# A change to a kernel

A Trainium2 kernel in raw Bass. Each change is traced through the code before it is run; then its result is given, and at the end why.

## The inputs

The reference program's inputs, by name, type and shape:

~~~text
L0_attn_x: float32 [8, 512, 512]
L0_attn_qkv_w: float32 [1536, 512]
L0_attn_qkv_norm_w: float32 [512]
L0_attn_proj_w: float32 [512, 512]
L0_attn_proj_norm_w: float32 [512]
L0_attn_norm_w: float32 [512]
L0_attn_s: float32 [16]
L0_ffn_W1: float32 [2048, 512]
L0_ffn_W2: float32 [512, 2048]
L0_ffn_W3: float32 [2048, 512]
~~~

## The kernel

This version passes the check below. Parts that the changes do not touch are left out, as marked.

~~~python
from contextlib import ExitStack
import numpy as np
import concourse.bass as bass
from concourse import mybir
ALU = mybir.AluOpType
ACT = mybir.ActivationFunctionType
AX = mybir.AxisListType
F32 = mybir.dt.float32
F16 = mybir.dt.float16
I32 = mybir.dt.int32
P = 128
EXPONENT = 0x7F800000
LN_EPS = 1e-5
RMS_EPS = float(np.finfo(np.float32).eps)
OUT_NORM_EPS = 1e-6
TINY = 1e-30
X_SCALE = 2.0 ** 11
W_SCALE = 2.0 ** 15
PRE_SCALE = 2.0 ** 14
QKV_SCALE = 2.0 ** 6
SCORE_SCALE = 2.0 ** -20
STATE_SCALE = 2.0 ** -23
def macaron_kernel(nc, x, qkv_w, qkv_norm_w, proj_w, proj_norm_w, norm_w, s, w1, w2, w3, out):
    B, T, D = x.shape
    H = w1.shape[0]
    HEADS = s.shape[0]
    HD = D // HEADS
    TT = T // P
    KT = D // P
    HT = H // P
    HG = P // HD
    GROUPS = HEADS // HG
    QKV_T = 3 * D // P
    PROJ_T = D // P
    QK_SCALE = float(HD) ** -0.5
    STAGES = 4
    FOURTHS = 4
    BUTTERFLIES = HT.bit_length() - 2
    CHUNKS = 4
    TERNS = 4
    assert (D, T, HG, QKV_T, PROJ_T, HT) == (512, 512, 4, 12, 4, 16)
    HID_SCALE = W_SCALE / D / 4
    FAST = 3
    PAIRS = HT // 2
    HALF = T // 2
    COMBOS = 7
    OUTS = 7
    ctx = ExitStack()
    with ctx:
        def sb(name, shape, dt=F32):
            return ctx.enter_context(nc.sbuf_tensor(name, shape, dt))
        def sem(name):
            return ctx.enter_context(nc.semaphore(name))
        w1t = sb("w1t", [P, 2, KT, H], F16)
        w3t = sb("w3t", [P, 2, KT, H], F16)
        w2t = sb("w2t", [P, HT, 2, D], F16)
        wqkv = sb("wqkv", [P, KT, 3 * D], F16)
        mask = sb("mask", [P, HEADS, P])
        xin = sb("xin", [P, TT, D])
        xt_whole = sb("xt", [P, KT * T])
        xt = xt_whole[:].bitcast(F16).rearrange("p (s a k t) -> p s a k t", s=2, a=2, k=KT)
        zt = sb("zt", [P, 2, KT, T], F16)
        cent = sb("cent", [P, 3, D])
        centred = cent[:, 0]
        halves = cent[:, 1:3].bitcast(F16).rearrange("p b (a d) -> p b a d", a=2)
        tern = cent[:].rearrange("p b d -> p (b d)").bitcast(F16).rearrange("p (r d) -> p r d", d=D)
        sizes = dict(x1=TT * D, hid=2 * D, gate=D, hfull=D, x2=TT * D, yt=KT * T, qs=HG * T // 2, ks=HG * T // 2,
                     kdec=(TT - 1) * P, flow=T, sc=2 * HG * P, state=(TT - 1) * HD, state_parts=(TT - 1) * HD,
                     states=HG * (TT - 1) * HD // 2)
        early_use = sizes["x1"] + sizes["hid"] + sizes["gate"] + sizes["hfull"] + KT * H + 2 * T
        late = dict(hid_f32=8 * P, streamed=2 * 3 * HALF, u_sums=2 * HALF)
        tail = dict(lam_t=GROUPS * P, junk=T, ident=P, hadamard=P, kept=2 * T)
        late_from = sum(sizes.values())
        work = sb("work", [P, max(late_from + sum(late.values()), early_use + sum(tail.values()))])
        at, offsets, start = {}, {}, 0
        for name, n in sizes.items():
            offsets[name] = start
            at[name] = work[:, start:start + n]
            start += n
        start = late_from
        for name, n in late.items():
            at[name] = work[:, start:start + n]
            start += n
        start = early_use
        for name, n in tail.items():
            at[name] = work[:, start:start + n]
            start += n
        x1 = at["x1"].rearrange("p (t d) -> p t d", t=TT)
        x2 = at["x2"].rearrange("p (t d) -> p t d", t=TT)
        yt = at["yt"].bitcast(F16).rearrange("p (s a k t) -> p s a k t", s=2, a=2, k=KT)
        hid = at["hid"].bitcast(F16).rearrange("p (b a t) -> p b a t", b=2, a=2)
        gate, hfull, flow = at["gate"], at["hfull"], at["flow"]
        plain_area = work[:, offsets["hid"]:offsets["hid"] + sizes["hid"] + sizes["gate"] + sizes["hfull"]]
        n_combos = 2 * COMBOS * P
        combos = plain_area[:, 0:n_combos].bitcast(F16).rearrange("p (b a i t) -> p b a i t", b=2, a=2, i=COMBOS)
        hid_f32 = at["hid_f32"].rearrange("p (i t) -> p i t", i=8)
        w2_sums = at["hid_f32"].rearrange("p (i d) -> p i d", i=4)
        streamed = at["streamed"].bitcast(F16).rearrange("p (b a i d) -> p b a i d", b=2, a=2, i=3)
        u_sums = at["u_sums"].rearrange("p (b d) -> p b d", b=2)
        junk = at["junk"]
        BLOCKS = 3
        qs = at["qs"].bitcast(F16).rearrange("p (h t) -> p h t", h=HG)
        ks = at["ks"].bitcast(F16).rearrange("p (h t) -> p h t", h=HG)
        wproj = at["qs"].bitcast(F16).rearrange("p (k d) -> p k d", k=KT)
        kdec = at["kdec"].bitcast(F16).rearrange("p (a e) -> p a e", a=2)
        sc = at["sc"].bitcast(F16).rearrange("p (b a h t) -> p b a h t", b=2, a=2, h=HG)
        q_parts = sb("q_parts", [P, 2, T], F16)
        k_parts = sb("k_parts", [P, 2, T], F16)
        k_turned_parts = sb("k_turned_parts", [P, 2, TT, P], F16)
        kT = sb("kT", [P, T])
        parts_dram = nc.dram_tensor("parts_dram", [2, 2, P, 2, T], F16, kind="Internal").ap()
        x1_dram = nc.dram_tensor("x1_dram", [B, P, TT, D], F32, kind="Internal").ap()
        x2_dram = nc.dram_tensor("x2_dram", [B, P, TT, D], F32, kind="Internal").ap()
        hid_dram = nc.dram_tensor("hid_dram", [HT, P, 2, T], F16, kind="Internal").ap()
        wproj_dram = nc.dram_tensor("wproj_dram", [P, KT, D], F16, kind="Internal").ap()
        w2_dram = nc.dram_tensor("w2_dram", [PAIRS, P, 2, 3, HALF], F16, kind="Internal").ap()
        norm_dram = nc.dram_tensor("norm_dram", [B, TT, P, 2 * D], F16, kind="Internal").ap()
        def rows_of(f):
            if f.n == 2 * B - 1:
                return x1
            whole = at["yt"] if f.x is yt else xt_whole[:]
            return whole.rearrange("p (t d) -> p t d", t=TT)
        def values(buffer):
            return buffer.rearrange("p t d -> p (t d)").bitcast(F16).rearrange("p (t g a e) -> p t g a e", t=TT, g=GROUPS, a=2)
        state = at["state"].rearrange("p (c e) -> p c e", c=TT - 1)
        state_parts = at["state_parts"].bitcast(F16).rearrange("p (a c e) -> p a c e", a=2, c=TT - 1)
        states = at["states"].bitcast(F16).rearrange("p (h c e) -> p h c e", h=HG, c=TT - 1)
        state_dram = nc.dram_tensor("state_dram", [2, P, 2, TT - 1, HD], F16, kind="Internal").ap()
        first = sizes["x1"] + sizes["hid"] + sizes["gate"] + sizes["hfull"]
        w2n = work[:, first:first + KT * H].rearrange("p (t h) -> p t h", t=KT)
        wst = work[:, first:first + 16 * D].rearrange("p (r d) -> p r d", r=16)
        early = w2t[:].rearrange("p j a d -> p (j a d)").bitcast(F32)
        n_stage = STAGES * 2 * D
        stage = early[:, 0:n_stage].rearrange("p (b m d) -> p b m d", b=STAGES, m=2)
        x_next = mask[:].rearrange("p h t -> p (h t)").rearrange("p (t d) -> p t d", t=TT)
        qst = x_next
        w2f = [xt_whole[:]] + [w2n[:, t, :] for t in range(KT - 1)]
        w_parts = [q_parts[:], k_parts[:]] + [v.bitcast(F16).rearrange("p (a d) -> p a d", a=2)
                                              for v in (kT[:], at["lam_t"])]
        keep = ([wqkv[:].rearrange("p k d -> p (k d)")[:, 2 * T * i:2 * T * (i + 1)] for i in range(6)]
                + [at["kept"].bitcast(F16)[:, 2 * T * i:2 * T * (i + 1)] for i in range(2)]
                + [at["x1"].bitcast(F16)[:, 2 * T * i:2 * T * (i + 1)] for i in range(4)]
                + [work[:, first + KT * H + T * i:first + KT * H + T * (i + 1)].bitcast(F16) for i in range(2)])
        w2_parts = [v.bitcast(F16).rearrange("p (j a d) -> p j a d", a=2, d=P)
                    for v in (kT[:], at["lam_t"], cent[:, 1], cent[:, 2])]
        first_hid = [v.rearrange("p (a t) -> p a t", a=2) for v in keep] + [hid[:, 0], hid[:, 1]]
        spill = [q_parts[:], k_parts[:]]
        f16_pair = [v.bitcast(F16).rearrange("p (a t) -> p a t", a=2) for v in (gate, hfull, kT[:])]
        second_hid = ([f16_pair[0], f16_pair[1], q_parts[:], k_parts[:], f16_pair[2]] + first_hid[12:16]
                      + [f16_pair[0], f16_pair[1]] + first_hid[12:16] + [f16_pair[0]])
        ident = at["ident"]
        hadamard = at["hadamard"].bitcast(F16).rearrange("p (b j) -> p b j", b=2)
        bits_p, bits_j = cent[:, 1, 0:P].bitcast(I32), cent[:, 1, P:2 * P].bitcast(I32)
        hadamard_f32 = cent[:, 0, 0:P]
        first_cent = zt[:].rearrange("p a k t -> p (a k t)").bitcast(F32).rearrange("p (t d) -> p t d", t=TT)
        lam_rev = sb("lam_rev", [P, TT - 1, HEADS])
        lam_out = sb("lam_out", [P, TT - 1, HEADS])
        lift, lower = sb("lift", [P, HEADS]), sb("lower", [P, HEADS])
        lower_col = sb("lower_col", [P, GROUPS])
        lam_T = sb("lam_T", [P, GROUPS])
        qnw_row = sb("qnw_row", [P, D])
        nw_row = sb("nw_row", [P, D])
        pw_row = sb("pw_row", [P, D])
        s_row = sb("s_row", [P, HEADS])
        s_col = sb("s_col", [P, GROUPS])
        small = k_turned_parts[:].rearrange("p a c e -> p (a c e)").bitcast(F32)
        rows = small[:, 0:64].rearrange("p (i j m) -> p i j m", i=2, j=HT)
        row_ss = small[:, 64:96].rearrange("p (j m) -> p j m", j=HT)
        row_sc = small[:, 96:128].rearrange("p (j m) -> p j m", j=HT)
        g_scale = sb("g_scale", [P, HT])
        l_scale = sb("l_scale", [P, HT])
        f2 = sb("f2", [P, HT])
        ss2 = sb("ss2", [P, KT, 4])
        tops = sb("tops", [P, 2])
        top_all = sb("top_all", [P, 2])
        ones2, top_pair = cent[0:2, 0, 0:P], cent[0:2, 0, P:P + 2]
        half = sb("half", [P, 4])
        w2_scale = sb("w2_scale", [P, 1])
        asum, asum_all = small[:, 128:144], small[:, 144:160]
        tiny = sb("tiny", [P, 16])
        ffn_unscale = sb("ffn_unscale", [P, 1])
        o_scale = sb("o_scale", [P, 1])
        proj_scale = sb("proj_scale", [P, 1])
# ... lines 184 to 192 left out
        def bank(name):
            return ctx.enter_context(nc.psum_tensor(name, [P, 512], F32))
# ... lines 195 to 201 left out
        g_ready, l_ready, d_ready = sem("g_ready"), sem("l_ready"), sem("d_ready")
        d_step = sem("d_step")
        gate_ready, hfull_ready = sem("gate_ready"), sem("hfull_ready")
# ... lines 205 to 221 left out
        hid_back = [sem(f"hid_back{j}") for j in range(HT)]
        flipped2 = [sem("flipped2_even"), sem("flipped2_odd")]
        x1_back = [sem(f"x1_back{t}") for t in range(TT)]
        k_turned, kd_f32, kd_hi, kd_lo = sem("k_turned"), sem("kd_f32"), sem("kd_hi"), sem("kd_lo")
# ... lines 226 to 249 left out
        ORDER = [("ffn1", 0), ("ffn1", 1), ("ffn1", 2), ("ffn1", 3), ("ffn2", 0), ("ffn1", 4), ("ffn2", 1), ("ffn2", 2),
                 ("ffn1", 5), ("ffn2", 3), ("ffn1", 6), ("ffn2", 4), ("ffn1", 7), ("ffn2", 5), ("ffn2", 6), ("ffn2", 7)]
        PER = 3 * HT
        def add(slots, at, steps):
            slots.setdefault(at, []).extend(steps)
        def feed_forward(n, slots):
            base = PER * (n - 2)
            which, batch = ORDER[n]
            finish = [("resid", t) for t in range(TT)]
            steps = [("begin", n)]
            for j in range(HT):
# ... lines 261 to 272 left out
                steps += slots.get(base + 3 * j + 2, [])
                if n == FAST - 1 and j >= 2 and j % 2 == 0:
                    steps += [("w2sums", j // 2 - 1)]
            if n == FAST - 1:
                steps += [("w2sums", PAIRS - 1)]
            return steps + ([("back", (batch, 0)), ("back", (batch, 1))] if which == "ffn2" else [])
        def fast_feed_forward(n, slots):
            base = PER * (n - 2)
            which, batch = ORDER[n]
            last = n == 2 * B - 1
            steps = [("begin", n)]
            for s_half in range(2):
                for p in range(PAIRS):
                    slot = base + (HT + PAIRS) * s_half + 3 * p
                    steps += [("hgate", (s_half, p)), ("w2stream", PAIRS * s_half + p)] + slots.get(slot, []) + [("hlin", (s_half, p))]
                    if which == "ffn2" and not last and p == PAIRS - 1:
                        steps += [("back", (batch, s_half))]
                    if n == FAST and s_half == 0 and p == 0:
                        steps += [("begin", n - 1), ("down", HT - 1)] + [("resid", t) for t in range(TT)] + [("begin", n)]
                    steps += [("hlow", (s_half, p, 0))] + slots.get(slot + 1, []) + [("hlow", (s_half, p, 1))]
# ... lines 293 to 296 left out
                    elif s_half:
                        steps += [("hdown", (0, PAIRS - 1)), ("hout", 0), ("resid", 0), ("resid", 1)] + slots.get(slot + 2, [])
                    elif n > FAST:
                        steps += [("begin", n - 1), ("hdown", (1, PAIRS - 1)), ("hout", 1), ("resid", 2), ("resid", 3), ("begin", n)]
                        steps += slots.get(slot + 2, [])
# ... lines 302 to 306 left out
        def norm_steps(key):
            return ([[("stat", key)], [("prep", (key, 0))]]
                    + [[("split", (key, t - 1)), ("prep", (key, t))] for t in range(1, TT)] + [[("split", (key, TT - 1))]])
        def attention_slots():
            slots, taken = {}, {}
            def norm(at, key):
                if key[0] in ("ffn1", "qkv"):
                    for t in range(TT):
                        add(slots, at - 2 + t // 2, [("rows", (key, t))])
                for i, steps in enumerate(norm_steps(key)):
                    assert at + i not in taken, (key, at + i, taken[at + i])
                    taken[at + i] = key
                    add(slots, at + i, steps)
            for b in range(B):
# ... lines 321 to 352 left out
                for t in range(TT):
                    add(slots, out_norm - 5 + t if b < B - 1 else end + 10 + t, [("rows", (("ffn2", b), t))])
                norm(out_norm, ("ffn2", b))
            add(slots, 4, [("early", 3)])
            for at, n in LATE_STORES.items():
# ... lines 358 to 364 left out
        FIRST_NORM, PERIOD, GROUP_PERIOD = -13, 78, 12
        LATE_STORES = {3: 1, 103: 3, 150: 4, 195: 5, 339: 8, 483: 11}
        SCALED = [slice(j, j + 1) for j in range(4)] + [slice(j, j + 2) for j in range(4, HT, 2)]
        def chunks_in(j):
            return 16 if j == 0 else 32 * (j // STAGES) + (16 if j % STAGES == 0 else 32)
        def gained(j):
            return 1 + next(n for n, js in enumerate(SCALED) if j < js.stop)
        def scaled(j, m):
            return gained(j) + (1 if j else m)
# ... lines 374 to 451 left out
        CHUNK_ORDER = (0, 2, 1, 3)
        SAME_HOME = {9: 0, 10: 1, 11: 5, 12: 6, 13: 7, 14: 8, 15: 9}
        SLOTS = attention_slots()
        STEPS = first_steps(SLOTS)
        for n in range(2, FAST):
            STEPS += feed_forward(n, SLOTS)
        for n in range(FAST, 2 * B):
            STEPS += fast_feed_forward(n, SLOTS)
        def bank_use(step, arg):
            if step == "v":
                return arg[1] % 2, 2
            if step in ("turn", "proj"):
                return arg[1] % 2, 1
            if step == "pv":
                return 1, 1
            return {"q": (0, 2), "k": (0, 2), "score": (0, 1), "kv": (1, 1)}.get(step)
# ... lines 468 to 485 left out
        def filled(step, arg):
            return USES[step, arg]
        def squares_before(t, scaled):
            return max(2 * t - 1, 0) if not scaled else 2 * t + (2 if t < TT - 1 else 1)
        def copied(step, arg, b):
            return COPIED[step, arg][b]
        def operand_of(n):
            return zt if n == 1 else yt if n % 2 else xt
        def token_tile(operand, t):
            if operand is zt:
                return zt[:, :, :, P * t:P * (t + 1)]
            return operand[:, t // 2, :, :, P * (t % 2):P * (t % 2 + 1)]
        def all_tokens(operand, part, k):
            return zt[:, part, k, :] if operand is zt else operand[:, :, part, k, :]
        def tiles_before(n):
            return HT * min(n, FAST) + 2 * HT * max(n - FAST, 0)
        def steps_before(n):
            return (HT - 1) * min(n, FAST) + 2 * (PAIRS - 1) * max(n - FAST, 0)
        def downs_before(n):
            return TT * min(n, FAST) + 2 * TT * max(n - FAST, 0)
        def pairs_before(n, s_half, p):
            return PAIRS * (2 * (n - FAST) + s_half) + p
        def halves_before(n, s_half):
            return 2 * (n - FAST) + s_half
        def wait_for_pair(engine, q):
            h, p = divmod(q, PAIRS)
            if p == PAIRS - 1:
                engine.wait_ge(d_ready, downs_before(FAST) + TT * (h + 1))
            else:
                engine.wait_ge(d_step, steps_before(FAST) + (PAIRS - 1) * h + p + 1)
        class FeedForward:
            def __init__(self, n):
                self.n, (self.which, self.batch), self.x = n, ORDER[n], operand_of(n)
        def norm_source(key):
            kind, b = key
            if kind == "ffn1":
                return {1: x_next, 2: x_next, 3: x1}.get(b, xin)
            return x1 if kind == "qkv" else x2
        def flips(key, t):
            return 16 * (2 * (NORM[key] - 1) + t // 2 + 1)
        def outputs_before(n):
            return sum(1 for which, _ in ORDER[:n] if which == "ffn2")
        def halves_of(n, t):
            return [slice(0, D // 2), slice(D // 2, D)] if n == 2 * B - 1 and t == TT - 1 else [slice(0, D)]
        def tokens_out(f):
            return (xin, x1) if f.which == "ffn1" else (rows_of(f), rows_of(f))
        def wait_for_rows(engine, f, s_half):
            if f.which == "ffn1":
                engine.wait_ge(x_loaded, 16 * f.batch)
                engine.wait_ge(x1_stored, 16 * f.batch)
            else:
                engine.wait_ge(x2_back[s_half], 16 * (f.batch + 1))
        def hidden(n, j):
            return first_hid[j] if n == 0 else hid[:, j % 2]
        block = ctx.enter_context(nc.Block())
        @block.sync
        def _(sp):
            def load_chunk(j):
                for m, mat in enumerate((w1, w3)):
                    sp.dma_start(stage[:, j % STAGES, m, :], mat[P * j:P * (j + 1), :]).then_inc(w_loaded[j % STAGES], 16)
            def quarter(q):
                src = qkv_w[q * D:(q + 1) * D, :] if q < 3 else proj_w
                return src.rearrange("(c p) d -> p c d", p=P)
            def load_quarter(q):
                for half in range(2):
                    rows_h = slice(2 * half, 2 * half + 2)
                    if q:
                        sp.wait_ge(q_sum, 2 * q - 1 + half)
                    sp.dma_start(qst[:, rows_h, :], quarter(q)[:, rows_h, :]).then_inc(qst_loaded[half], 16)
            def load_w2(t, half):
                cols = slice(half * H // 2, (half + 1) * H // 2)
                sp.dma_start(w2n[:, t, cols], w2[P * t:P * (t + 1), cols]).then_inc(w2_loaded[t], 16)
# ... lines 558 to 564 left out
            def operand_free(n):
                if n >= 4:
                    sp.wait_ge(l_ready, tiles_before(n - 1))
                    if ORDER[n - 2][0] == "ffn2":
                        sp.wait_ge(y_stored, 16 * outputs_before(n - 1))
            for step, arg in STEPS:
# ... lines 571 to 618 left out
                elif step == "reload":
# ... lines 620 to 630 left out
                    sp.dma_start(second_hid[j], hid_dram[j]).then_inc(hid_back[j], 16)
                elif step == "resid" and f.batch == B - 1 and f.which == "ffn2":
                    for i, cols in enumerate(halves_of(n, arg)):
                        if arg % 2:
# ... lines 635 to 638 left out
                elif step == "store" or (step == "resid" and arg == TT - 1 and n not in LATE_STORES.values()):
                    done = FeedForward(arg) if step == "store" else f
                    sp.wait_ge(res_done, TT * (done.n + 1))
                    if done.which == "ffn2":
                        sp.dma_start(out_tiles[bass.ds(done.batch * TT, TT)].rearrange("t p d -> p t d"), rows_of(done)
                                     ).then_inc(y_stored, 16)
# ... lines 645 to 661 left out
                elif step == "back":
                    batch, s_half = arg
                    if n < 2 * B - 1:
                        sp.wait_ge(l_ready, tiles_before(n) + (HT * (s_half + 1) if n >= FAST else HT))
                    sp.wait_ge(x2_stored, 16 * (batch + 1))
                    two = slice(2 * s_half, 2 * s_half + 2)
# ... lines 668 to 743 left out
                elif step == "split":
                    key, t = arg
                    sp.wait_ge(ln_lo, TT * (NORM[key] - 1) + (t + 1))
                    turned = halves[:, t % 2].rearrange("p a d -> p (a d)")
                    if key[0] == "ffn2":
                        sp.dma_start(norm_dram[key[1], t], turned).then_inc(flipped[t % 2], 16)
                    else:
# ... lines 751 to 760 left out
                elif step == "unpark":
                    batch, t = arg
                    sp.wait_ge(flipped[t % 2], flips(("ffn2", batch), t))
                    target = operand_of(ORDER.index(("ffn2", batch)))
                    operand_free(ORDER.index(("ffn2", batch)))
                    sp.dma_start_transpose(token_tile(target, t).rearrange("p a k t -> p (a k) t"), norm_dram[batch, t]
                                           ).then_inc(flipped2[batch % 2], 16)
            sp.wait_ge(y_stored, 16 * (B - 1 + TT + 1))
        @block.gpsimd
        def _(pool):
            chain = [0]
            def link(ins):
                chain[0] += 1
                ins.then_inc(pool_chain, 1)
                pool.wait_ge(pool_chain, chain[0])
# ... lines 776 to 782 left out
            for step, arg in STEPS:
# ... lines 784 to 816 left out
                elif step == "w2sums":
                    p = arg
                    pool.wait_ge(d_step, steps_before(FAST - 1) + p + 1)
                    pool.wait_ge(w2_final_lo, HT)
                    if p:
# ... lines 822 to 857 left out
        def _(act):
# ... lines 859 to 864 left out
            def sum_squares(v, out, done):
                if squares:
                    act.wait_ge(*squares[-1])
                nc.scalar.activation(junk, v, ACT.Square, accum_out=out).then_inc(done, 1)
                squares.append((done, 1 + sum(1 for d, _ in squares if d is done)))
            def square_sum(a, t, scaled):
                i = squares_before(t, scaled)
                if scaled:
                    act.wait_ge(o_scaled, TT * a + t + 1)
                if i >= 2:
                    act.wait_ge(o_stats, 2 * TT * a + i - 1)
                sums = o_squares[:, TT * scaled + t:TT * scaled + t + 1]
                nc.scalar.activation(squares_out[:, i % 2], x2[:, t, :], ACT.Square, accum_out=sums).then_inc(o_stats, 1)
            for step, arg in STEPS:
# ... lines 879 to 972 left out
                elif step == "hgate":
                    s_half, p = arg
                    done = tiles_before(n) + HT * s_half + 2 * p
                    act.wait_ge(g_ready, done + 2)
                    if n == FAST and s_half + p == 0:
                        act.wait_ge(w2_sum_lo, 2 * PAIRS)
                    for e, tile in enumerate((p, p + PAIRS)):
                        act.wait_ge(lo_ready, done if n == FAST and s_half + p == 0 else done - 1 + e)
                        nc.scalar.activation(hid_f32[:, 2 * e:2 * e + 2].rearrange("p i t -> p (i t)"),
                                             g_bank[:, HALF * e:HALF * (e + 1)], ACT.Silu,
                                             scale=g_scale[:, tile:tile + 1]).then_inc(gate_ready, 1)
                elif step == "hlin":
# ... lines 985 to 988 left out
                    else:
                        act.wait_ge(d_ready, downs_before(FAST))
                    nc.scalar.copy(combos[:, q % 2, 0, 0:COMBOS:COMBOS - 1], hid_f32[:, 1:8:6]).then_inc(hi_ready, 1)
                    act.wait_ge(hid_sums, 3 * q + 3)
                    nc.scalar.copy(combos[:, q % 2, 0, 1:COMBOS - 1], hid_f32[:, 2:7]).then_inc(hi_ready, 1)
                elif step == "hout":
                    h = halves_before(n, arg)
                    act.wait_ge(d_ready, downs_before(FAST) + 4 * h + 1)
                    if h:
                        act.wait_ge(rows_added, h)
# ... lines 999 to 1034 left out
                elif step == "v":
# ... lines 1036 to 1038 left out
                    if t == 0 and batch:
                        act.wait_ge(x2_stored, 16 * batch)
                        act.wait_ge(ln_norm, TT * (NORM["ffn2", batch - 1] + 1))
                    nc.scalar.mul(values(x2)[:, t, :, 0, :],
                                  a_bank[b][:].rearrange("p (g e) -> p g e", g=GROUPS), QKV_SCALE / X_SCALE).then_inc(a_free[b], 1)
# ... lines 1044 to 1079 left out
        def _(dve):
            chain = [0]
            def link(ins):
                chain[0] += 1
                ins.then_inc(dve_chain, 1)
                dve.wait_ge(dve_chain, chain[0])
            def power(out, in_, flip):
                if flip:
                    return nc.vector.tensor_scalar(out.bitcast(I32), in_.bitcast(I32), EXPONENT, EXPONENT,
                                                   ALU.bitwise_and, ALU.bitwise_xor)
                return nc.vector.tensor_scalar(out.bitcast(I32), in_.bitcast(I32), EXPONENT, None, ALU.bitwise_and)
            def inverse_norm(out, ss, doublings=0):
                link(nc.vector.tensor_scalar(out.bitcast(I32), ss.bitcast(I32), 24, None, ALU.logical_shift_right))
                return nc.vector.tensor_scalar(out.bitcast(I32), out.bitcast(I32), -float(1 << 23), float(189 + doublings << 23),
                                               ALU.mult, ALU.add)
            dve.wait_ge(pool_const, 2)
            for step, arg in STEPS:
# ... lines 1097 to 1257 left out
                elif step == "low":
# ... lines 1259 to 1261 left out
                    nc.vector.tensor_tensor(parts[:, 1, :], hfull, parts[:, 0, :], ALU.subtract).then_inc(lo_ready, 1)
                elif step == "resid" and n < FAST:
                    t = arg
                    dve.wait_ge(d_ready, n * TT + (t + 1))
# ... lines 1266 to 1304 left out
                elif step == "hout":
                    s_half, h = arg, halves_before(n, arg)
                    src, dst = tokens_out(f)
                    down = downs_before(FAST) + 4 * h
                    first_rows, second_rows = 2 * s_half + 1, 2 * s_half
                    p6_p1, p7, p4_p5, p2_p3 = d_bank
# ... lines 1311 to 1316 left out
                    def evict(rows, cols, bank, added):
                        nc.vector.scalar_tensor_tensor(out=dst[:, rows, cols], in0=bank[:, cols], scalar=ffn_unscale[:],
                                                       in1=added[:, rows, cols], op0=ALU.mult, op1=ALU.add).then_inc(u_done, 1)
# ... lines 1320 to 1322 left out
                    if h:
                        dve.wait_ge(res_done, TT * FAST + 2 * h)
                    nc.vector.scalar_tensor_tensor(out=u_sums[:, 1], in0=p7[:, 0:HALF], scalar=ffn_unscale[:], in1=u_sums[:, 0],
                                                   op0=ALU.mult, op1=ALU.add).then_inc(u_done, 1)
# ... lines 1327 to 1436 left out
                    nc.vector.scalar_tensor_tensor(out=k_parts[:, 1, :], in0=a_bank[b][:], scalar=QKV_SCALE / X_SCALE,
                                                   in1=k_parts[:, 0, :], op0=ALU.mult, op1=ALU.subtract).then_inc(a_free[b], 1)
                elif step == "v":
                    t = arg[1]
                    b, fill = filled(step, arg)
                    dve.wait_ge(a_ready[b], fill)
                    dve.wait_ge(a_free[b], copied(step, arg, b) + 1)
                    v = values(x2)[:, t]
                    nc.vector.scalar_tensor_tensor(out=v[:, :, 1, :], in0=a_bank[b][:].rearrange("p (g e) -> p g e", g=GROUPS),
                                                   scalar=QKV_SCALE / X_SCALE, in1=v[:, :, 0, :], op0=ALU.mult,
                                                   op1=ALU.subtract).then_inc(a_free[b], 1)
                elif step == "kturn":
                    ag = arg[0] * GROUPS + arg[1]
                    dve.wait_ge(k_turned, 16 * (ag + 1))
                    if ag:
                        dve.wait_ge(kd_lo, ag)
                    turned = kT[:, 0:(TT - 1) * P]
                    link(nc.vector.tensor_tensor(turned.rearrange("p (c e) -> p c e", c=TT - 1), k_turned_parts[:, 0, 0:TT - 1, :],
                                                 k_turned_parts[:, 1, 0:TT - 1, :], ALU.add))
                    decayed = turned.rearrange("p (c h d) -> p c h d", c=TT - 1, h=HG)
                    rates = lam_rev[:, :, HG * arg[1]:HG * (arg[1] + 1)].rearrange("p c (h a) -> p c h a", a=1)
                    nc.vector.tensor_tensor(decayed, decayed, rates.to_broadcast([P, TT - 1, HG, HD]), ALU.mult).then_inc(kd_f32, 1)
                elif step == "kdlow":
                    ag = arg[0] * GROUPS + arg[1]
                    dve.wait_ge(kd_hi, ag + 1)
                    nc.vector.tensor_tensor(kdec[:, 1, :], kT[:, 0:(TT - 1) * P], kdec[:, 0, :], ALU.subtract).then_inc(kd_lo, 1)
                elif step == "score":
                    a, g, c = arg
                    n_sc = TT * (a * GROUPS + g) + c
                    b, fill = filled(step, arg)
                    dve.wait_ge(a_ready[b], fill)
                    if n_sc:
                        dve.wait_ge(sc_lo, n_sc)
                    masked = flow.rearrange("p (h t) -> p h t", h=HG)
                    nc.vector.scalar_tensor_tensor(out=masked, in0=a_bank[b][:].rearrange("p (h t) -> p h t", h=HG),
                                                   scalar=SCORE_SCALE, in1=mask[:, HG * g:HG * (g + 1), :], op0=ALU.mult,
                                                   op1=ALU.mult).then_inc(a_free[b], 1)
                elif step == "sclow":
                    a, g, c = arg
                    n_sc = TT * (a * GROUPS + g) + c
                    masked = flow.rearrange("p (h t) -> p h t", h=HG)
                    dve.wait_ge(sc_hi, n_sc + 1)
                    nc.vector.tensor_tensor(sc[:, c % 2, 1], masked, sc[:, c % 2, 0], ALU.subtract).then_inc(sc_lo, 1)
                elif step == "state":
                    g = arg[1]
                    ag = arg[0] * GROUPS + g
                    b, _ = filled("kv", arg)
                    dve.wait_ge(a_free[b], copied("kv", arg, b) + 1)
                    for c in range(1, TT - 1):
                        if c > 1:
                            dve.wait_ge(state_done, (TT - 2) * ag + (c - 1))
                        nc.vector.scalar_tensor_tensor(out=state[:, c, :], in0=state[:, c - 1, :], scalar=lam_T[:, g:g + 1],
                                                       in1=state[:, c, :], op0=ALU.mult, op1=ALU.add).then_inc(state_done, 1)
                    dve.wait_ge(state_hi, ag + 1)
                    nc.vector.tensor_tensor(state_parts[:, 1], state, state_parts[:, 0], ALU.subtract).then_inc(state_lo, 1)
                elif step == "pv":
                    a, g, c = arg
                    b, fill = filled(step, arg)
                    dve.wait_ge(a_ready[b], fill)
                    turns = a_bank[b][:].rearrange("p (r e) -> p r e", r=4)
                    o = x2[:, c, P * g:P * (g + 1)]
                    if c == 0:
                        nc.vector.tensor_reduce(o, turns[:, 1:3].rearrange("p a e -> p e a"), AX.X, ALU.add).then_inc(a_free[b], 1)
                    else:
                        done = 2 * ((a * GROUPS + g) * (TT - 1) + c - 1)
                        nc.vector.tensor_tensor(o.rearrange("p (h e) -> p h e", h=HG), turns[:, 0].rearrange("p (h e) -> p h e", h=HG),
                                                lam_out[:, c - 1, HG * g:HG * (g + 1)].rearrange("p (h a) -> p h a", a=1)
                                                .to_broadcast([P, HG, HD]), ALU.mult).then_inc(o_sum, 1)
                        dve.wait_ge(o_sum, done + 1)
                        nc.vector.tensor_tensor(o, turns[:, 1], o, ALU.add).then_inc(o_sum, 1)
                        dve.wait_ge(o_sum, done + 2)
                        nc.vector.tensor_tensor(o, turns[:, 2], o, ALU.add).then_inc(a_free[b], 1)
                elif step == "proj":
                    a, t = arg
                    b, fill = filled(step, arg)
                    dve.wait_ge(a_ready[b], fill)
                    added = x1 if a == B - 1 else x2
                    if added is x2:
                        dve.wait_ge(x1_back[t], 16 * (a + 1))
                    nc.vector.scalar_tensor_tensor(out=x2[:, t, :], in0=a_bank[b][:],
                                                   scalar=proj_scale[:], in1=added[:, t, :], op0=ALU.mult,
                                                   op1=ALU.add).then_inc(a_free[b], 1)
        @block.tensor
        def _(pe):
            pe.wait_ge(pool_const, 1)
            def take(step, arg):
                b, _ = USES[step, arg]
                free = copied(step, arg, b)
                if free:
                    pe.wait_ge(a_free[b], free)
                return b
            for step, arg in STEPS:
                if step == "begin":
                    f = FeedForward(arg)
                    n = f.n
                elif step == "warm":
                    for _ in range(arg):
                        nc.tensor.matmul(d_bank[0][:, 0:P], ident, ident, start=True, stop=True)
                elif step == "top_turn":
                    pe.wait_ge(w2_tops, 1)
                    nc.tensor.transpose(a_bank[0][0:2, 0:P], tops[:, 0:2], ident).then_inc(w2_tops_turned, 1)
                elif step == "top_spread":
                    pe.wait_ge(w2_top, 1)
                    nc.tensor.matmul(a_bank[1][:, 0:2], ones2, top_pair, start=True, stop=True).then_inc(w2_all, 1)
                elif step == "w2pair":
                    i, banks = arg, pair_bank[arg % 4]
                    if i == 0:
                        pe.wait_ge(dve_const, 2)
                        for b in range(4):
                            pe.wait_ge(w2_turned[b], 16 * (KT if b < 2 else KT - 1))
                    elif i == 3:
                        pe.wait_ge(gate_ready, 2 * HT)
                        pe.wait_ge(hfull_ready, 2 * HT)
                    elif i >= 4:
                        pe.wait_ge(w2_final_lo, 2 * (i - 3))
                        if i == 4:
                            for b in (2, 3):
                                pe.wait_ge(w2_turned[b], 16 * KT)
                    for second in range(2):
                        for j, sign in ((i, 0), (i + HT // 2, second)):
                            for part in range(2):
                                ins = nc.tensor.matmul(banks[second][:], hadamard[:, sign, :], w2t[:, j, part, :],
                                                       start=(j == i and part == 0), stop=(j > i and part == 1))
                    ins.then_inc(w2_had, 1)
                elif step in ("gate", "lin"):
                    j = arg
                    src = f.x
                    wt, dst, done = (w1t, g_bank, g_ready) if step == "gate" else (w3t, l_bank, l_ready)
                    if step == "gate" and j == 0:
                        if n == 0:
                            pe.wait_ge(w_turned[0], 16)
                            for t in range(TT):
                                pe.wait_ge(x_low, t + 1)
                                block_t = slice(P * t, P * (t + 1))
                                for k in range(KT):
                                    for wp, xp in ((0, 0), (0, 1), (1, 0)):
                                        ins = nc.tensor.matmul(dst[:, block_t], wt[:, wp, k, 0:P], token_tile(src, t)[:, xp, k],
                                                               start=(k == 0 and wp == xp), stop=(k == KT - 1 and wp == 1))
                            ins.then_inc(done, 1)
                            continue
                        else:
                            for t in (2, 3):
                                pe.wait_ge(flipped[t % 2], flips(("ffn1", f.batch), t))
                    if n == 0:
                        tile = 2 * j + (step == "lin")
                        pe.wait_ge(w_turned[tile % 4], 16 * (tile // 4 + 1))
                    if n or j:
                        pe.wait_ge(gate_ready if step == "gate" else hfull_ready, n * HT + j)
                    for k in range(KT):
                        for wp, xp in ((0, 0), (0, 1), (1, 0)):
                            ins = nc.tensor.matmul(dst[:], wt[:, wp, k, P * j:P * (j + 1)], all_tokens(src, xp, k),
                                                   start=(k == 0 and wp == xp), stop=(k == KT - 1 and wp == 1))
                    ins.then_inc(done, 1)
                elif step == "down":
                    j = arg
                    if n == 1:
                        parts = second_hid[j]
                        pe.wait_ge(hid_back[j], 16)
                    else:
                        parts = hidden(n, j)
                        pe.wait_ge(lo_ready, n * HT + (j + 1))
                    if n == 0:
                        pe.wait_ge(w2_final_lo, max(2 * j + 1, 12) if j < HT // 2 else HT)
                    for t in range(TT):
                        if j == 0 and n:
                            pe.wait_ge(res_done, (n - 1) * TT + t + 1)
                        for hp, wp in ((0, 0), (0, 1), (1, 0)):
                            ins = nc.tensor.matmul(d_bank[t][:], parts[:, hp, P * t:P * (t + 1)], w2t[:, j, wp, :],
                                                   start=(j == 0 and hp == wp), stop=(j == HT - 1 and hp == 1))
                        if j == HT - 1:
                            ins.then_inc(d_ready, 1)
                    if j < HT - 1:
                        ins.then_inc(d_step, 1)
                elif step in ("hgate", "hlin"):
                    s_half, p = arg
                    done = tiles_before(n) + HT * s_half + 2 * p
                    wt, dst, ready, copied_out = ((w1t, g_bank, g_ready, gate_ready) if step == "hgate"
                                                  else (w3t, l_bank, l_ready, hfull_ready))
                    if step == "hgate" and p == 0:
                        if f.which == "ffn1":
                            for t in (2 * s_half, 2 * s_half + 1):
                                pe.wait_ge(flipped[t % 2], flips(("ffn1", f.batch), t))
                        else:
                            pe.wait_ge(flipped2[f.batch % 2], 16 * TT * (f.batch // 2 + 1))
                    pe.wait_ge(copied_out, done)
                    for e, tile in enumerate((p, p + PAIRS)):
                        for k in range(KT):
                            for wp, xp in ((0, 0), (0, 1), (1, 0)):
                                ins = nc.tensor.matmul(dst[:, HALF * e:HALF * (e + 1)], wt[:, wp, k, P * tile:P * (tile + 1)],
                                                       f.x[:, s_half, xp, k, :], start=(k == 0 and wp == xp),
                                                       stop=(k == KT - 1 and wp == 1))
                        ins.then_inc(ready, 1)
                elif step == "hdown":
                    s_half, p = arg
                    q, h = pairs_before(n, s_half, p), halves_before(n, s_half)
                    pe.wait_ge(lo_ready, tiles_before(n) + HT * s_half + 2 * p + 2)
                    pe.wait_ge(w2_streamed[q % 2], 16 * (q // 2 + 1))
                    if p == 0:
                        pe.wait_ge(w2_sum_lo, 2 * PAIRS)
                        pe.wait_ge(res_done, TT * FAST)
                    extra = streamed[:, q % 2]
                    left, right = slice(0, HALF), slice(HALF, D)
                    products = ((0, w2t[:, p, :, left], d_bank[0], left, True),
                                (4, extra[:, :, 2], d_bank[0], right, False),
                                (6, extra[:, :, 0], d_bank[1], left, True),
                                (3, w2t[:, p, :, right], d_bank[2], right, True),
                                (1, extra[:, :, 1], d_bank[2], left, False),
                                (2, w2t[:, p + PAIRS, :, left], d_bank[3], left, True),
                                (5, w2t[:, p + PAIRS, :, right], d_bank[3], right, False))
                    for m, (combo, weights, bank_m, cols, opens) in enumerate(products):
                        if p == 0 and h and opens:
                            pe.wait_ge(u_done, OUTS * (h - 1) + {0: 2, 2: 3, 3: 5, 5: 7}[m])
                        for hp, wp in ((0, 0), (0, 1), (1, 0)):
                            ins = nc.tensor.matmul(bank_m[:, cols], combos[:, q % 2, hp, combo, :], weights[:, wp, :],
                                                   start=(p == 0 and opens and hp == wp), stop=(p == PAIRS - 1 and hp == 1),
                                                   skip_group_check=True)
                        if p == PAIRS - 1 and m in (1, 2, 4):
                            ins.then_inc(d_ready, 1)
                        elif p == PAIRS - 1 and m == COMBOS - 1:
                            ins.then_inc(d_ready, 1)
                    if p < PAIRS - 1:
                        ins.then_inc(d_step, 1)
                elif step == "turn":
                    key, t = arg
                    b, _ = filled(step, arg)
                    if t < 3:
                        pe.wait_ge(ln_norm, t + 1 if t < 2 else TT)
                    else:
                        pe.wait_ge(first_norm, 1)
                    for k in range(KT):
                        ins = nc.tensor.transpose(turn_bank[t][:, P * k:P * (k + 1)], first_cent[:, t, P * k:P * (k + 1)], ident)
                    ins.then_inc(a_ready[b], 1)
                elif step == "v":
                    t = arg[1]
                    b = take(step, arg)
                    for k in range(KT):
                        for part in range(2):
                            ins = nc.tensor.matmul(a_bank[b][:], zt[:, part, k, P * t:P * (t + 1)], wqkv[:, k, 2 * D:3 * D],
                                                   start=(k == 0 and part == 0), stop=(k == KT - 1 and part == 1))
                    ins.then_inc(a_ready[b], 1)
                elif step in ("q", "k"):
                    a, g = arg
                    b = take(step, arg)
                    if step == "q" and g == 0:
                        if a == 0:
                            for r in range(TERNS):
                                pe.wait_ge(q_turned[r], 16 * 16 // TERNS)
                        for tokens, t_last in ((slice(0, 3 * P), (1, 2)), (slice(3 * P, T), (3,))):
                            for t in t_last:
                                pe.wait_ge(flipped[t % 2], flips(("qkv", a), t))
                            for k in range(KT):
                                for part in range(2):
                                    ins = nc.tensor.matmul(a_bank[b][:, tokens], wqkv[:, k, 0:P], zt[:, part, k, tokens],
                                                           start=(k == 0 and part == 0), stop=(k == KT - 1 and part == 1))
                        ins.then_inc(a_ready[b], 1)
                        continue
                    col = "qk".index(step) * D + P * g
                    for k in range(KT):
                        for part in range(2):
                            ins = nc.tensor.matmul(a_bank[b][:], wqkv[:, k, col:col + P], zt[:, part, k, :],
                                                   start=(k == 0 and part == 0), stop=(k == KT - 1 and part == 1))
                    ins.then_inc(a_ready[b], 1)
                elif step == "score":
                    a, g, c = arg
                    b = take(step, arg)
                    if c == 0:
                        pe.wait_ge(q_moved, 16 * BLOCKS * (a * GROUPS + (g + 1)))
                        pe.wait_ge(k_moved, 16 * BLOCKS * (a * GROUPS + (g + 1)))
                    for h in range(HG):
                        ins = nc.tensor.matmul(a_bank[b][:, P * h:P * (h + 1)], ks[0:BLOCKS * HD, h, P * c:P * (c + 1)],
                                               qs[0:BLOCKS * HD, h, P * c:P * (c + 1)], start=True, stop=True)
                    ins.then_inc(a_ready[b], 1)
                elif step == "kv":
                    a, g = arg
                    b = take(step, arg)
                    pe.wait_ge(kd_lo, a * GROUPS + (g + 1))
                    if g == 0:
                        pe.wait_ge(a_free[1 - b], copied("v", (a, TT - 2), 1 - b) + 2)
                    v = values(x2)
                    for c in range(TT - 1):
                        for kp, vp in ((0, 0), (0, 1), (1, 0)):
# ... lines 1718 to 1748 left out
_INS = ["L0_attn_x", "L0_attn_qkv_w", "L0_attn_qkv_norm_w", "L0_attn_proj_w", "L0_attn_proj_norm_w", "L0_attn_norm_w",
        "L0_attn_s", "L0_ffn_W1", "L0_ffn_W2", "L0_ffn_W3"]
def kernel(**inputs):
# ... lines 1752 to 1757 left out
    for name in _INS:
        a = _np.ascontiguousarray(inputs[name])
        arrays[f"in_{name}_dram"] = a
        args.append(nc.dram_tensor(f"in_{name}_dram", a.shape, _mybir.dt.from_np(a.dtype), kind="ExternalInput").ap())
    args.append(nc.dram_tensor("out_0_dram", inputs["L0_attn_x"].shape, _mybir.dt.float32, kind="ExternalOutput").ap())
# ... lines 1763 to 1765 left out
~~~

## The check

Each version is built for the chip and then run in the instruction-level simulator with its race detector on. The run must end, and the outputs must be finite and agree with the reference within bounds. A version can fail by a data race, a semaphore race, a deadlock, NaN or inf, wrong values, a read of memory that it has not written, or a refusal by the build. The simulator fills memory that was never written with NaN and refuses most reads of bytes that still belong to an earlier tile. The race detector takes semaphore waits and drains, with what follows from them, as order. Queue order serves between TensorE's matmuls and transposes, except in the row-tile case below; on another engine it does not order a compute instruction's write after an earlier compute instruction's read, whatever the distance. It also counts as data races, when nothing orders them, two engines on one PSUM bank and 32-partition quadrant, reads included; two matmuls from different row tiles of one tiling mode into one bank and quadrant; and two Pool instructions in which different Q7 cores both read or both write the same 16 partitions, the cores being counted from each operand's start partition. A wait on an engine's compute instruction covers its earlier compute instructions. Most reads of SBUF or PSUM bytes last written under another tensor's name are refused, padding included.

## Change 1, to the kernel above

~~~diff
--- before.py
+++ after.py
@@ -40,7 +40,7 @@
     TERNS = 4
     assert (D, T, HG, QKV_T, PROJ_T, HT) == (512, 512, 4, 12, 4, 16)
     HID_SCALE = W_SCALE / D / 4
-    FAST = 3
+    FAST = 15
     PAIRS = HT // 2
     HALF = T // 2
     COMBOS = 7
@@ -1574,6 +1574,8 @@
                                                                start=(k == 0 and wp == xp), stop=(k == KT - 1 and wp == 1))
                             ins.then_inc(done, 1)
                             continue
+                        elif f.which == "ffn2":
+                            pe.wait_ge(flipped2[f.batch % 2], 16 * TT * (f.batch // 2 + 1))
                         else:
                             for t in (2, 3):
                                 pe.wait_ge(flipped[t % 2], flips(("ffn1", f.batch), t))
~~~

### Trace

1. Hunk 1 sets `FAST = 15`. With 16 entries in `ORDER`, phases n=2..14 now use `feed_forward`, and only n=15, ("ffn2", 7), uses `fast_feed_forward`. Counts from `tiles_before`, `steps_before` and `downs_before` shift past phase 3, and `w2sums` moves to n=14. Hunk 2 adds, for an ffn2 phase at plain `gate` j=0, a PE wait on `flipped2[f.batch % 2]`.

2. Are the counts consistent? `tiles_before(15)` = 240, and each plain phase increments `g_ready` and `l_ready` 16 times, so 15×16 = 240. `tiles_before(16)` would be 272: `hgate` and `hlin` give 2×8×2 = 32. `steps_before(15)` = 225, from 15 per phase through `if j < HT - 1`. `downs_before(15)` = 60, four per phase. `steps_before(14)` = 210 serves `w2sums`, whose p=0 waits for 211, the first down of n=14. These agree.

3. Does the new wait cover the operand? `unpark` increments `flipped2[batch % 2]` by 16 for each of four tiles. Batch 0 (n=4) waits 64, batch 1 (n=6) waits 64 on the odd semaphore, batch 6 (n=14) waits 16·4·4 = 256. These equal the totals when all tiles have landed. The fast form waits for the same value at `p == 0`, so no earlier requirement is placed on `unpark`. Batch 7 at n=15 retains the `hgate` wait. A later same-parity batch cannot top up the count unnoticed: its `unpark` follows `operand_free`, which waits for `l_ready` of an earlier phase.

4. Is ffn1 input complete? Plain gate waits for t=2 and t=3. `flips` for t=2 counts both DMAs on `flipped[0]`, and t=3 both on `flipped[1]`, so four tiles are covered. This asks for the second half at the start rather than at `s_half` 1. Could that deadlock? Only if those splits are slotted after the phase begins; `attention_slots` is partly left out, so its placement is not settled here.

5. Are shapes legal? `all_tokens(xt, part, k)` gives [P, 2, 256], 512 moving columns into one 2 KiB bank, as n=2 already issues. `down` uses `hid[:, j % 2]` and four whole `d_bank` tiles. No allocation depends on `FAST`; every name keeps its bytes.

6. Can rows be loaded back over a live operand? `feed_forward` appends both `back` steps for ffn2. SP waits `l_ready >= tiles_before(n) + HT`; for n=4 that is 64+16 = 80, after the last lin. Gate 15 precedes lin 15 on PE, and PE matmuls complete in order according to the Trainium skill's TensorE page. Hence both operand reads are over. The `x2_stored` wait covers the DRAM source.

7. Does residual addition wait for those rows? `tokens_out` gives `rows_of(f)` for ffn2 and `wait_for_rows` waits `x2_back`, but the plain DVE `resid` body after `d_ready` is left out. The printed code does not show the call. The ffn2 returns in `feed_forward` and the `n >= FAST` test in `back` show a plain ffn2 path being provided for.

8. Is PSUM handed over? Plain `down` at j=0 waits `res_done >= (n-1)*TT + t + 1`: for n=4, 13 through 16. At n=15, `hdown` p=0 waits `res_done >= 60`, meaning all of n=14. The code before it issues `("begin", 14)`, `("down", 15)`, four `resid`, then begins 15 again. The bank transition closes.

9. Is the fast preparation ready at n=15? ACT waits `w2_sum_lo >= 16` before writing `hid_f32`, which aliases `w2_sums`; PE also waits for it before `hdown`. `hlin` waits `d_ready >= 60` before replacing hid bytes with `combos`. `wait_for_pair` uses 225 and 60 as bases, so streamed slots free correctly.

10. Are stores right? At n=14, SP's ordinary resid store waits `res_done >= 60`. Phase 15 keeps the special final-row stores. `LATE_STORES` names phases 1, 3, 4, 5, 8, 11; SP waits for each phase's `res_done`, so a store cannot read early.

11. Values: ordinary products use the same scales and `w2t` as n=2, and `w2sums` still precedes the only combined phase. No numerical fault appears.

12. The riskiest new access is PE's ffn2 operand read in plain gate; it is closed by the added `pe.wait_ge(flipped2[...])`. The unseen residual wait and norm slots leave some risk, respectively of a race or a deadlock. The printed evidence forecasts a pass.

Verdict before the run: it passes the check (chance of passing: 64 in 100).

### Result

The version passed the check. It also gave the right result on a Trainium2 chip.

## Why change 1 passed

A near version failed with a data race:

~~~text
RaceCondition: Single-core race (core 0)
READ(work) without proper synchronization with prior op WRITE(work) that updates flipped2_even to 80, but this READ only waited on flipped2_even >= 64. The prior op is SDMA packets on HWDGE queue of SP (qSPDynamicHW) engines 0,1,2,3,4,5,6,7,8,9,10,11,12,13,14,15 (#423 on engine 0).
Prior Instruction I-880 :  SP DmaTransposeAnt wait:S[l_ready]>=96 out=[dt.float16@work_set+12288:[[31232, 128], [256, 8], [1, 128]]] in=[dt.float16@norm_dram_set+1048576:[[1024, 128], [1, 1024]]] tile_src_rows=16 tile_src_cols=128  update:S[flipped2_even]+=16
[cut]
~~~

From that version to this one:

~~~diff
--- before.py
+++ after.py
@@ -1575,4 +1575,6 @@
                             ins.then_inc(done, 1)
                             continue
+                        elif f.which == "ffn2":
+                            pe.wait_ge(flipped2[f.batch % 2], 16 * TT * (f.batch // 2 + 1))
                         else:
                             for t in (2, 3):
~~~

With `FAST = 15`, ffn2 phases 4, 6, 7, 9, 11, 13 and 14 run the plain `gate`, whose operand is filled by `unpark` DMA transposes that increment `flipped2`. The easiest break is PE reading before those land. The near version lacks the `elif`, so an ffn2 phase fell into `else` and waited on `flips(("ffn1", f.batch), t)`, an earlier norm of the same batch that says nothing about `unpark`.

The message fits. Its source offset 1048576 is 2 × 524288, so batch 2, tile 0. `l_ready` 96 is `tiles_before(6)`, as `operand_free(7)` asks for ("ffn2", 2). The destination offset 12288 in fp16 is 6144 fp32, the start of `yt`, operand of n=7. Four tiles of batch 0 make 64, this one makes 80. The reader had only 64; it is not named, likely the phase 7 gate matmul.

The added `pe.wait_ge(flipped2[f.batch % 2], 16 * TT * (f.batch // 2 + 1))` asks for 128 there: all four tiles. In the starting kernel the same wait stands in `hgate` at `p == 0`. The rule, from the DMA page, is that only a DMA's full completion count shows its data landed.

The trace in hindsight. Step 3 decided it: it matched the added wait to the four `unpark` increments per batch, and 64 for batches 0 and 1 and 256 for batch 6 recount correctly; the near version's message shows the race without that line. Step 12 named the same access. The trace did not say that an ffn2 phase would otherwise take the ffn1 wait in `else`. Steps 4 and 7 rested on left-out lines (`attention_slots`, the plain `resid` body), and step 7 leaned on a plain ffn2 path seeming provided for. The pass settles both for the simulator's schedule, and the chip run gave the right result.

To carry over. When a phase constant sends a new kind of phase through an older code path, check that the path waits on the semaphore raised by that kind's own producer DMA, at its full count, and not on the one used by the phases that took the path before.
